# Retiming of the DVE-offloaded exp tiles in the first post-phase-A attention segment, and reordering of side work around the feed-forward steps

A Trainium2 kernel in raw Bass for eight cores, reviewed for correctness before it was run.

## The reference

~~~python
import numpy as np
import jax
import jax.numpy as jnp
def _softmax(x, axis=-1):
    return jax.nn.softmax(x, axis=axis)
def _gelu(x):
    return jax.nn.gelu(x, approximate=True)
def _silu(x):
    return jax.nn.silu(x)
def _sigmoid(x):
    return jax.nn.sigmoid(x)
def _layernorm(x, axis=-1, eps=1e-5):
    m = jnp.mean(x, axis=axis, keepdims=True)
    v = jnp.var(x, axis=axis, keepdims=True)
    return (x - m) / jnp.sqrt(v + eps)
def _scatter_add(tgt, idx, src, axis=0):
    return tgt.at[idx].add(src)
def _segment_sum(src, seg, n):
    return jax.ops.segment_sum(src, seg, n)
kernel_name = 'mk_seq_preln_d1_jaxref_1024_330d30'
def setup_inputs(seed: int = 0):
    np.random.seed(seed)
    _w = jnp.asarray
    def _L0_attn_setup():
        import jax, jax.numpy as jnp
        import numpy as np
        KEY_DIM = 64
        key = jax.random.key(seed)
        ks = jax.random.split(key, 5)
        B, N, D, H, K, V = (2, 2048, 1024, 16, 64, 64)
        scale = 0.02
        return {'x': jax.random.normal(ks[0], (B, N, D), dtype=jnp.float32), 'query_proj': jax.random.normal(ks[1], (H, K, D), dtype=jnp.float32) * scale, 'key_proj': jax.random.normal(ks[2], (D, K), dtype=jnp.float32) * scale, 'value_proj': jax.random.normal(ks[3], (D, V), dtype=jnp.float32) * scale, 'output_proj': jax.random.normal(ks[4], (D, H, V), dtype=jnp.float32) * scale}
    _L0_attn_in = _L0_attn_setup()
    def _L0_ffn_setup():
        import jax, jax.numpy as jnp
        import numpy as np
        D_MODEL = 1024
        M = 64
        INNER = 16
        key = jax.random.key(seed)
        ks = jax.random.split(key, 9)
        def init(k, shape, fan_in):
            bound = 1.0 / np.sqrt(fan_in)
            return jax.random.uniform(k, shape, jnp.float32, -bound, bound)
        x = jax.random.normal(ks[0], (16, 4096, D_MODEL), dtype=jnp.float32)
        Win = init(ks[1], (D_MODEL, M), D_MODEL)
        bin_ = init(ks[2], (M,), D_MODEL)
        W1 = init(ks[3], (M, INNER), 1)
        b1 = init(ks[4], (M, INNER), 1)
        W2 = init(ks[5], (M, INNER), INNER)
        b2 = init(ks[6], (M,), INNER)
        Wout = init(ks[7], (M, D_MODEL), M)
        bout = init(ks[8], (D_MODEL,), M)
        return {'x': x, 'Win': Win, 'bin_': bin_, 'W1': W1, 'b1': b1, 'W2': W2, 'b2': b2, 'Wout': Wout, 'bout': bout}
    _L0_ffn_in = _L0_ffn_setup()
    _d = {
        "L0_attn_x": _L0_attn_in["x"],
        "L0_attn_query_proj": _L0_attn_in["query_proj"],
        "L0_attn_key_proj": _L0_attn_in["key_proj"],
        "L0_attn_value_proj": _L0_attn_in["value_proj"],
        "L0_attn_output_proj": _L0_attn_in["output_proj"],
        "L0_ffn_Win": _L0_ffn_in["Win"],
        "L0_ffn_bin_": _L0_ffn_in["bin_"],
        "L0_ffn_W1": _L0_ffn_in["W1"],
        "L0_ffn_b1": _L0_ffn_in["b1"],
        "L0_ffn_W2": _L0_ffn_in["W2"],
        "L0_ffn_b2": _L0_ffn_in["b2"],
        "L0_ffn_Wout": _L0_ffn_in["Wout"],
        "L0_ffn_bout": _L0_ffn_in["bout"],
    }
    _x0 = _d["L0_attn_x"]
    _d["L0_attn_x"] = jax.random.normal(jax.random.fold_in(jax.random.key(seed), 1), (4, 4096, 1024), dtype=_x0.dtype)
    del _x0
    return _d
def reference(L0_attn_x, L0_attn_query_proj, L0_attn_key_proj, L0_attn_value_proj, L0_attn_output_proj, L0_ffn_Win, L0_ffn_bin_, L0_ffn_W1, L0_ffn_b1, L0_ffn_W2, L0_ffn_b2, L0_ffn_Wout, L0_ffn_bout):
    def _L0_attn_ref(x, query_proj, key_proj, value_proj, output_proj):
        import jax, jax.numpy as jnp
        import numpy as np
        KEY_DIM = 64
        B, D = (x.shape[0], x.shape[-1])
        r = x.reshape(B, -1, D)
        q = jnp.einsum('bnd,hkd->bnhk', r, query_proj)
        k = jnp.einsum('bmd,dk->bmk', r, key_proj)
        v = jnp.einsum('bmd,dv->bmv', r, value_proj)
        sim = jnp.einsum('bnhk,bmk->bnhm', q, k) / jnp.sqrt(jnp.asarray(KEY_DIM, dtype=r.dtype))
        attn = jax.nn.softmax(sim, axis=-1)
        o = jnp.einsum('bnhm,bmv->bnhv', attn, v)
        out = jnp.einsum('bnhv,dhv->bnd', o, output_proj)
        return out.reshape(x.shape)
    def _L0_ffn_ref(x, Win, bin_, W1, b1, W2, b2, Wout, bout):
        import jax, jax.numpy as jnp
        import numpy as np
        D_MODEL = 1024
        M = 64
        INNER = 16
        s = jnp.einsum('btd,dm->btm', x, Win) + bin_
        h = jax.nn.relu(s[..., None] * W1 + b1)
        g = jnp.einsum('btmh,mh->btm', h, W2) + b2
        out = jnp.einsum('btm,md->btd', g, Wout) + bout
        return out
    x = L0_attn_x
    x = x + _L0_attn_ref(_layernorm(x, axis=-1), L0_attn_query_proj, L0_attn_key_proj, L0_attn_value_proj, L0_attn_output_proj)
    x = x + _L0_ffn_ref(_layernorm(x, axis=-1), L0_ffn_Win, L0_ffn_bin_, L0_ffn_W1, L0_ffn_b1, L0_ffn_W2, L0_ffn_b2, L0_ffn_Wout, L0_ffn_bout)
    return x
~~~

## The kernel before

This version passed the check below.

Parts that the change does not touch are left out, as marked.

~~~python
import contextlib
import math
import numpy as np
import ml_dtypes
import concourse.bass as bass
import concourse.mybir as mybir
from concourse.bass_utils import run_bass_kernel_spmd
from concourse.alu_op_type import AluOpType as ALU
F32 = mybir.dt.float32
BF16 = mybir.dt.bfloat16
AF = mybir.ActivationFunctionType
D = 1024
DCH = 8
NOWN = 2048
NFULL = 4096
NHP = 8
NK = 4
NTW = 512
NTILES = 32
NSLAB = 8
OTILES = 16
EPS = 1e-5
NPT = 8
SEGS = [(0, hp, 4 * sl, 4 * sl + 4) for sl in range(2) for hp in range(4)]
SEGS += [(0, hp, 0, 8) for hp in range(4, NHP)]
SEGS += [(0, hp, 4 * sl, 4 * sl + 4) for sl in range(2, NSLAB) for hp in range(NHP)]
SEGS += [(k, hp, 0, 32) for k in range(1, NK) for hp in range(NHP)]
OFF = {1: [(8, 16), (24, 28)], 2: [(8, 16), (24, 28)], 3: [(8, 20)]}
OFFS = [[] if k == 0 else OFF[k] for k, _, _, _ in SEGS]
CHUNKS = [[c for c in range(a, b) if c not in dict(OFFS[s])] for s, (_, _, a, b) in enumerate(SEGS)]
OFF_TILES = [(s, o) for s in range(len(SEGS)) for o in range(len(OFFS[s]))]
OFF_NO = {t: j for j, t in enumerate(OFF_TILES)}
SEG_AT = [0]
for _c in CHUNKS:
    SEG_AT.append(SEG_AT[-1] + len(_c))
NG = SEG_AT[-1]
SEG_OF = [s for s in range(len(SEGS)) for _ in CHUNKS[s]]
NE = 4
SCORE_SCALE = 0.125 * math.log2(math.e) * 2.0 ** 23
POLY = (2.0441215200, 2.6636315355, -2.2010429926, 14.1465820490)
POLY_SHIFT = 6.207302235
LAST = NK - 1
GROUPS = [[4 * b + t for t in range(4)] for b in range(LAST)] + [[12, 13], [14, 15]]
GROUP_OF = {t: gi for gi, ts in enumerate(GROUPS) for t in ts}
def last_part(s):
    return SEGS[s][3] == 32
def queries_of(s):
    k, i, a, b = SEGS[s]
    return [("Q", k, c) for c in ([i] if k < LAST else [2 * (i % 4), 2 * (i % 4) + 1])]
def pv_at(s, r):
    d = 1 if SEGS[s][0] == 0 else 2
    if r < d:
        return []
    if r < 3 * d:
        return list(range(3 * (r - d), 3 * (r - d) + 3))
    return [2 * r, 2 * r + 1]
def phase_a_order():
    def slab(s):
        return [("tr", i, 0) for i in range(4 * s, 4 * s + 4)] + [("K", s, 0)]
    def q(k, *chunks):
        return [("Q", k, c) for c in chunks]
    tr = slab(1)
    o = [("V", 0, 0)] + q(0, 1) + tr[:1] + q(0, 2) + tr[1:2] + q(0, 3) + tr[2:3] + q(0, 4) + tr[3:]
    o += [("V", 1, 0)] + q(0, 5, 6, 7)
    for s in range(2, NSLAB):
        o += slab(s) + [("V", s, 0)]
    return o + q(1, *range(NHP))
QUERIES_IN = [[], [], [], [], [0, 1, 2], [3], [4, 5], [6, 7]]
def output_parts(b):
    op = [[("op", 4 * b + t, h) for h in range(2)] for t in range(4)]
    fo = [("fo", 4 * b + t, h) for t in range(4) for h in range(2)]
    return op + [[], [("s2", b, 0)], fo[0:4], fo[4:8]]
def later_order():
    o = []
    for p in range(24):
        k, i = 1 + p // NHP, p % NHP
        if i == 0:
            parts = output_parts(k - 1)
        if k < LAST:
            rest = [("Q", k + 1, c) for c in QUERIES_IN[i]] + parts[i]
        elif i < 4:
            rest = parts[2 * i] + parts[2 * i + 1]
        else:
            rest = [[("op", 12, 0), ("op", 12, 1), ("op", 13, 0), ("op", 13, 1)],
                    [("s2", 3, 0)],
                    [("fo", t, h) for t in (12, 13) for h in range(2)],
                    [("oq", t, h) for t in (14, 15) for h in range(2)]][i - 4]
        seg = len(SEGS) - 24 + p
        here = [("E", OFF_NO[seg, j], h) for j in range(p > 0, len(OFFS[seg])) for h in range(2)]
        ahead = [("E", OFF_NO[seg + 1, 0], h) for h in range(2)] if p < 23 and OFFS[seg + 1] else []
        o += here + rest[:1] + ahead + rest[1:]
    return o + [("ot", LAST, NHP - 1)]
USES = phase_a_order() + later_order()
USE_NO = {u: n for n, u in enumerate(USES)}
def slab_buf(s):
    return s if s < 4 else 4 if s % 2 == 0 else 0
def heads_moved(n):
    k = 8 * LAST
    return 16 * (n // 2 + 1) if n < k else 16 * (k // 2) + 32 * ((n - k) // 2 + 1)
class Dry:
    def wait_ge(self, *a, **k):
        return self
    then_inc = matmul = transpose = tensor_copy = tensor_scalar = tensor_tensor = wait_ge
    scalar_tensor_tensor = bn_stats = bn_aggr = wait_ge
SLOT = 92
FIRST_SLOT = 140
SCORES = 22
SWITCH = 20
HALF = 12
PIECE = 22
PE_LAG = 10
TR_LAG = 6
def pace(pe_side, dve_side):
    at = {}
    moves = []
    now = [-2]
    pe_lag = dve_lag = 0
    def note(name, value, later=0):
        at[name, value] = now[0] + later + (dve_lag / SLOT if name in ("sev", "exv", "nrm", "agg") else 0)
        if name in ("trd", "otd"):
            moves.append((name, value - 1))
    def ok(need, lag):
        return all(v <= 0 or at.get((name, v), 1 << 30) <= now[0] - lag for name, v in need)
    pe, dve = pe_side(Dry(), note), dve_side(Dry(), note)
    head = {"pe": next(pe), "dve": next(dve)}
    counts = {w: {} for w in ("pe_s", "pe_v", "pe", "dve_s", "dve_v", "dve")}
    def run(which, gen, where):
        counts[where][now[0]] = counts[where].get(now[0], 0) + 1
        head[which] = next(gen, None)
    def force(want, where):
        n = 0
        while not ok(want, -TR_LAG):
            mm = [("smd", v if name == "sev" else USE_NO["E", v - 1, 1] + 1)
                  for name, v in want if v > 0]
            if not ok(mm, 0) and ok(head["pe"], -TR_LAG):
                run("pe", pe, "pe" + where)
                n += 1
            else:
                assert head["dve"] is not None and ok(head["dve"][0], -TR_LAG), (now, head)
                run("dve", dve, "dve" + where)
        return n
    for g in range(-2, NG + 1):
        now[0] = g
        slot = SLOT if g >= 16 else FIRST_SLOT
        forced = 0
        if g + 2 < NG:
            s = SEG_OF[g + 2]
            mc = CHUNKS[s][g + 2 - SEG_AT[s]]
            want = [("sev", USE_NO.get(q, -1) + 1) for q in queries_of(s)]
            want.append(("sev", USE_NO.get(("K", mc // 4, 0), -1) + 1))
            if g == -2:
                want.append(("sev", USE_NO["V", 0, 0] + 1))
            forced += force(want, "_s")
        ends = [s for s in range(len(SEGS)) if g == SEG_AT[s + 1]]
        for s in ends:
            if last_part(s):
                note("onr", 8 * SEGS[s][0] + SEGS[s][1] + 1)
                note("otd", 8 * SEGS[s][0] + SEGS[s][1] + 1, TR_LAG)
            dve_lag += 110 if last_part(s) else 75
        if g < 0 or g >= NG:
            continue
        s = SEG_OF[g]
        halves = pv_at(s, g - SEG_AT[s])
        want = [("sev", USE_NO["V", CHUNKS[s][h // 2] // 4, 0] + 1) for h in halves]
        off = [o for o, (_, r) in enumerate(OFFS[s]) if r == g - SEG_AT[s]]
        j = OFF_NO[s, off[0]] + 1 if off else 0
        forced += force(want + [("exv", j)], "_v")
        if off:
            note("epv", j)
        pe_lag = min(pe_lag + PIECE * forced, PE_LAG)
        t = SCORES + HALF * (len(halves) + 2 * len(off)) + (SWITCH if halves or forced else 0)
        switch = 0 if halves or forced else SWITCH
        while head["pe"] is not None and ok(head["pe"], 1):
            if pe_lag + t + switch + PIECE - slot > PE_LAG:
                break
            run("pe", pe, "pe")
            t += switch + PIECE
            switch = 0
        pe_lag = max(0, pe_lag + t - slot)
        room = slot + (20 if g + 1 in SEG_AT else 115)
        while head["dve"] is not None and ok(head["dve"][0], 1) and dve_lag + head["dve"][1] <= room:
            dve_lag += head["dve"][1]
            run("dve", dve, "dve")
        dve_lag = max(0, dve_lag - slot)
    return counts, moves
def build_nc():
    nc = bass.Bass("TRN2", target_bir_lowering=False)
    x_own = nc.dram_tensor("x_own", [NOWN, D], F32, kind="ExternalInput").ap()
    x_oth = nc.dram_tensor("x_oth", [NOWN, D], F32, kind="ExternalInput").ap()
    wq_d = nc.dram_tensor("wq", [NHP, 128, DCH * 128], F32, kind="ExternalInput").ap()
    wk_d = nc.dram_tensor("wk", [128, DCH * 64], F32, kind="ExternalInput").ap()
    wv_d = nc.dram_tensor("wv", [128, DCH * 64], F32, kind="ExternalInput").ap()
    wp_d = nc.dram_tensor("wp", [128, DCH * D], F32, kind="ExternalInput").ap()
    win_d = nc.dram_tensor("win2", [128, DCH * 128], F32, kind="ExternalInput").ap()
    wout_d = nc.dram_tensor("wout2", [128, D], F32, kind="ExternalInput").ap()
    w1p_d = nc.dram_tensor("w1p", [128, 8], F32, kind="ExternalInput").ap()
    b1p_d = nc.dram_tensor("b1p", [128, 8], F32, kind="ExternalInput").ap()
    w2p_d = nc.dram_tensor("w2p", [128, 8], F32, kind="ExternalInput").ap()
    bin2_d = nc.dram_tensor("bin2", [128, 1], F32, kind="ExternalInput").ap()
    b2h_d = nc.dram_tensor("b2h", [128, 1], F32, kind="ExternalInput").ap()
    bout_d = nc.dram_tensor("boutbc", [128, D], F32, kind="ExternalInput").ap()
    ident_d = nc.dram_tensor("ident", [128, 128], BF16, kind="ExternalInput").ap()
    out_d = nc.dram_tensor("out", [NOWN, D], F32, kind="ExternalOutput").ap()
    xo_r = x_own.rearrange("(t p) d -> t p d", p=128)
    xt_r = x_oth.rearrange("(t p) d -> t p d", p=128)
    out_r = out_d.rearrange("(t p) d -> t p d", p=128)
    def xtile(i):
        return xo_r[i] if i < OTILES else xt_r[i - OTILES]
    st = contextlib.ExitStack()
    with st:
        def sbuf(name, shape, dt):
            return st.enter_context(nc.sbuf_tensor(name, shape, dt))
        def psum(name, shape):
            return st.enter_context(nc.psum_tensor(name, shape, F32))
        def sem(name):
            return st.enter_context(nc.semaphore("sem_" + name))
        wqb = sbuf("wqb", [128, NHP, DCH, 128], BF16)
        xtra = sbuf("xtra", [128, 4, D], F32)
        wpb = xtra[:, :, :].rearrange("p t d -> p (t d)").bitcast(BF16).rearrange("p (c d) -> p c d", d=D)
        wkb = sbuf("wkb", [128, DCH, 128], BF16)
        wvb = sbuf("wvb", [128, DCH, 64], BF16)
        winb = sbuf("winb", [128, DCH, 128], BF16)
        woutb = sbuf("woutb", [128, D], BF16)
        identb = sbuf("identb", [128, 128], BF16)
        boutbc = sbuf("boutbc_s", [128, D], F32)
        ones1 = sbuf("ones1", [1, 128], F32)
        w1p = sbuf("w1p_s", [128, 8], F32)
        b1p = sbuf("b1p_s", [128, 8], F32)
        b1adj = sbuf("b1adj", [128, 8], F32)
        w2p = sbuf("w2p_s", [128, 8], F32)
        bin2 = sbuf("bin2_s", [128, 1], F32)
        b2h = sbuf("b2h_s", [128, 1], F32)
        mhalf = sbuf("mhalf", [128, 1], F32)
        lnst = sbuf("lnst", [128, 4, 12], F32)
        lnmv = sbuf("lnmv", [128, 4, 2], F32)
        lnve = sbuf("lnve", [128, 4, 1], F32)
        rstd = sbuf("rstd", [128, 4, 1], F32)
        k2t = sbuf("k2t", [128, NFULL], BF16)
        vab = sbuf("vab", [128, 32, 65], BF16)
        r1t = sbuf("r1t", [128, 5, DCH, NTW], BF16)
        qt = sbuf("qt", [128, 2, NHP, NTW], BF16)
        ot = sbuf("ot", [128, 2, NHP, NTW], BF16)
        ptu = sbuf("ptu", [128, NPT, 1024], BF16)
        xbuf = sbuf("xbuf", [128, 4, D], F32)
        r1u = sbuf("r1u", [128, 4, D], BF16)
        oacc = sbuf("oacc", [128, NHP, 2, 260], F32)
        zrec = sbuf("zrec", [128, 2, 2, 4, 1], F32)
        on = sbuf("on", [128, 2, 4, 128], BF16)
        g2b = sbuf("g2b", [128, NTW], BF16)
        s2sb = sbuf("s2sb", [128, NTW], F32)[:, :]
        hz = [sbuf(f"hz{q}", [128, NTW], F32)[:, :] for q in range(2)]
        hr = [sbuf(f"hr{q}", [128, NTW], F32)[:, :] for q in range(2)]
        gacc = [sbuf(f"gacc{q}", [128, NTW], F32)[:, :] for q in range(2)]
        zt = [hz[0][:, 0:256], hz[0][:, 256:512], hz[1][:, 0:256], hz[1][:, 256:512]]
        warm = sbuf("warm", [128, 1], F32)
        r2t = r1t[:, 4]
        peb = r1t[:, 0].rearrange("p c t -> p (c t)").rearrange("p (n x) -> p n x", n=NE)
        etmp = oacc[:, :, :, :].rearrange("p a b c -> p (a b c)")
        ez, em, eu, ew = (etmp[:, 1024 * i:1024 * (i + 1)] for i in range(4))
        ez_i, em_i = ez.bitcast(mybir.dt.int32), em.bitcast(mybir.dt.int32)
        sps = [psum("spa", [128, 1024]), psum("spb", [128, 1024])]
        obk = psum("ob", [128, 1024])
        side = [psum("sda", [128, NTW]), psum("sdb", [128, NTW])]
        osum = obk[:, :].rearrange("p (h x) -> p h x", h=2)[:, :, 0:260]
        idl = sem("ident_load")
        small = sem("small_loads")
        xl = [sem(f"xload{q}") for q in range(4)]
        xol = [sem(f"xload_pool{q}") for q in range(4)]
        xtl = [sem(f"xtra_load{q}") for q in range(4)]
        wkl, wvl, wpl, winl, woutl = (sem(n + "_load") for n in ("wk", "wv", "wp", "win", "wout"))
        wql = [sem(f"wq_load{c}") for c in range(NHP)]
        boutl = sem("bout_load")
        ost = [sem(f"ostore{q}") for q in range(4)]
        pset = sem("pool_set")
        wset = sem("warm_set")
        veps = sem("var_eps")
        rsd = sem("rstd_set")
        bad = sem("bout_added")
        b1s = sem("b1adj_set")
        bns = sem("bn_stats")
        agg = sem("ln_aggr")
        nrm = sem("normed")
        sev = sem("side_evac")
        oev = sem("o_evac")
        rcp = sem("z_recip")
        onr = sem("o_normed")
        ffn = sem("ffn_op")
        gac = sem("g_accum")
        g2c = sem("g2_cast")
        pol = sem("poly_step")
        exv = sem("exped_by_dve")
# ... lines 292 to 337 left out
        def pe_side(te, note):
            for n, (kind, a, b) in enumerate(USES):
# ... lines 340 to 387 left out
                elif kind == "E":
# ... lines 389 to 392 left out
                    wait_ev(te, need)
                    c = OFFS[seg][o][0]
                    r = te.matmul(bank[:], k2t[64 * b:64 * b + 64, c * 128:(c + 1) * 128],
                                  queries(SEGS[seg][0], SEGS[seg][1], b), start=True, stop=True)
                elif kind == "ot":
                    yield [free, ("onr", 8 * a + b + 1)]
# ... lines 399 to 403 left out
                elif kind in ("op", "oq"):
# ... lines 405 to 413 left out
                    for c in range(heads):
                        if c:
                            yield []
                        r = te.matmul(bank[:], ot[:, blk % 2, c, t * 128:(t + 1) * 128],
                                      wpb[:, c, b * 512:(b + 1) * 512],
                                      start=(c == 0), stop=(c == heads - 1))
                elif kind == "s2":
                    li = NTILES + GROUPS[a][-1]
                    yield [free, ("trd", li + 1)]
# ... lines 423 to 427 left out
                    for j in range(DCH):
                        if j:
                            yield []
                        w = 128 * len(GROUPS[a])
                        r = te.matmul(bank[:, 0:w], winb[:, j, :], r2t[:, j, 0:w],
                                      start=(j == 0), stop=(j == DCH - 1))
# ... lines 434 to 444 left out
        def pv_half(te, s, h):
            k, hp, a, b = SEGS[s]
            n = len(CHUNKS[s])
            i, hd = h // 2, h % 2
            g = SEG_AT[s] + i
# ... lines 450 to 456 left out
        def pv_off(te, s, o):
            j = OFF_NO[s, o]
            te.wait_ge(exv, j + 1)
            for hd in range(2):
                for c in range(4):
                    r = te.matmul(osum[:, hd, c * 65:(c + 1) * 65],
                                  peb[:, j % NE, hd * 512 + c * 128:hd * 512 + (c + 1) * 128],
                                  vab[:, OFFS[s][o][0], :], start=False, stop=False, skip_group_check=True)
            r.then_inc(epv, 1)
        def ln_stats_a(v, li):
# ... lines 467 to 489 left out
        def dve_side(v, note):
            stats = norms = 4
            late = []
            for n, (kind, a, b) in enumerate(USES):
                ahead = [u[1] for u in USES[n:n + 4] if u[0] == "tr" and n]
                while ahead and stats <= ahead[-1]:
                    yield [], 70
                    ln_stats_a(v, stats)
# ... lines 498 to 500 left out
                    note("agg", stats)
                ahead = [u[1] for u in USES[n:n + 2] if u[0] == "tr" and n]
                while ahead and norms <= ahead[-1]:
                    yield [("agg", norms + 1)], 82
                    ln_norm(v, norms)
# ... lines 506 to 535 left out
                elif kind in ("op", "oq"):
# ... lines 537 to 540 left out
                    v.tensor_tensor(xh, xh, bank[:], op=ALU.add).then_inc(sev, 1)
                elif kind == "s2":
                    w = 128 * len(GROUPS[a])
                    v.tensor_copy(s2sb[:, 0:w], bank[:, 0:w]).then_inc(sev, 1)
                else:
# ... lines 546 to 555 left out
                if kind == "E" and b == 1:
# ... lines 557 to 576 left out
                    note("exv", j + 1)
                if late:
                    li = late.pop()
                    yield [("agg", li + 1)], 82
                    ln_norm(v, li)
                    note("trd", li + 1, TR_LAG)
                if kind == "op" and b == 1:
# ... lines 584 to 589 left out
                    note("agg", li + 1)
                    if USES[n + 1][0] != "s2":
                        late.append(li)
                    else:
                        yield [("agg", li + 1)], 82
                        ln_norm(v, li)
                        note("trd", li + 1, TR_LAG)
                if kind == "s2":
                    f = 16 * a
                    v.wait_ge(sev, n + 1)
# ... lines 600 to 628 left out
        def _(te):
# ... lines 630 to 664 left out
            for g in range(-2, NG):
# ... lines 666 to 669 left out
                if g + 2 < NG:
                    s = SEG_OF[g + 2]
                    k, hp, a, b = SEGS[s]
                    r = g + 2 - SEG_AT[s]
                    if r == 0 and s > 0:
# ... lines 675 to 690 left out
                if g >= 0:
                    s = SEG_OF[g]
                    k, hp, a, b = SEGS[s]
                    for h in pv_at(s, g - SEG_AT[s]):
                        if h == 0 and s > 0:
                            before = SEGS[s - 1]
                            if before[0] == 0:
                                te.wait_ge(oev, s)
# ... lines 699 to 702 left out
                        pv_half(te, s, h)
                    for o, (_, r) in enumerate(OFFS[s]):
                        if r == g - SEG_AT[s]:
                            pv_off(te, s, o)
# ... lines 707 to 733 left out
            r.then_inc(s2t, 1)
            te.wait_ge(g2c, len(GROUPS))
            for t in GROUPS[-1]:
                for h in range(2):
# ... lines 738 to 740 left out
        def o_out(v, s):
            k, hp, a, b = SEGS[s]
            v.wait_ge(pvd, s + 1)
            if k == 0:
# ... lines 745 to 910 left out
        def _(e):
# ... lines 912 to 931 left out
            for kind, n in moves:
# ... lines 933 to 937 left out
                if t == GROUPS[GROUP_OF[t]][0]:
                    wait_ev(e, USE_NO["s2", GROUP_OF[t] - 1, 0] if t else USE_NO["V", 6, 0])
                tile_transpose(e, n, r2t[:, :, t % 4 * 128:t % 4 * 128 + 128])
            for n, t in enumerate(GROUPS[-1]):
# ... lines 942 to 945 left out
_NC_CACHE = {}
def _get_nc():
    if "nc" not in _NC_CACHE:
        _NC_CACHE["nc"] = build_nc()
    return _NC_CACHE["nc"]
# ... lines 951 to 1001 left out
~~~

## The change

The first segment of query block 1 follows phase A directly, when the Vector engine is still behind, so its two offloaded score tiles (chunks 8 and 24) are consumed later: at positions 25 and 29 instead of 16 and 28. This gives the Vector engine more time to exponentiate them before the tensor engine needs them. In the last block, the offload work for the next segment is also placed ahead of an `s2` or `fo` step that opens a segment's side work. That fills the wait for the transposes or the feed-forward chain with useful work.

~~~diff
--- before.py
+++ after.py
@@ -26,8 +26,9 @@
 SEGS += [(0, hp, 4 * sl, 4 * sl + 4) for sl in range(2, NSLAB) for hp in range(NHP)]
 SEGS += [(k, hp, 0, 32) for k in range(1, NK) for hp in range(NHP)]
 OFF = {1: [(8, 16), (24, 28)], 2: [(8, 16), (24, 28)], 3: [(8, 20)]}
 OFFS = [[] if k == 0 else OFF[k] for k, _, _, _ in SEGS]
+OFFS[len(SEGS) - 24] = [(8, 25), (24, 29)]
 CHUNKS = [[c for c in range(a, b) if c not in dict(OFFS[s])] for s, (_, _, a, b) in enumerate(SEGS)]
 OFF_TILES = [(s, o) for s in range(len(SEGS)) for o in range(len(OFFS[s]))]
 OFF_NO = {t: j for j, t in enumerate(OFF_TILES)}
 SEG_AT = [0]
@@ -87,9 +88,10 @@
                     [("oq", t, h) for t in (14, 15) for h in range(2)]][i - 4]
         seg = len(SEGS) - 24 + p
         here = [("E", OFF_NO[seg, j], h) for j in range(p > 0, len(OFFS[seg])) for h in range(2)]
         ahead = [("E", OFF_NO[seg + 1, 0], h) for h in range(2)] if p < 23 and OFFS[seg + 1] else []
-        o += here + rest[:1] + ahead + rest[1:]
+        late = rest[0][0] not in ("s2", "fo")
+        o += here + rest[:late] + ahead + rest[late:]
     return o + [("ot", LAST, NHP - 1)]
 USES = phase_a_order() + later_order()
 USE_NO = {u: n for n, u in enumerate(USES)}
 def slab_buf(s):
~~~

## The check

The check is the build for the chip, then a run in the instruction-level simulator with its race detector on. The run must end, and the outputs must be finite and agree with the reference within bounds. The ways it can end:

A. it passes
B. a data race: two accesses to the same memory (SBUF, PSUM or DRAM) that nothing orders, a PSUM bank conflict among them
C. a semaphore race: a wait that different increments can meet, or an increment or clear that is not ordered with a wait and can change what the wait sees
D. deadlock or hang: instructions wait on each other for ever, whether the build finds the cycle, the simulator stops, or the run times out
E. NaN or inf turns up in an output or on the way
F. wrong values: finite, but they differ from the reference by more than the check allows
G. a read of memory that was never written or still holds another tile's data, or an access out of bounds
H. the build refuses the kernel: no space, an operand or instruction that the hardware rules do not allow, or a check of the builder such as low-precision accumulation
I. the chip stops the program with an error

## The review, before the run

**Segment arithmetic.** `SEGS` holds 8 + 4 + 48 + 24 = 84 entries, so `OFFS[len(SEGS) - 24]` is segment 60, `(1, 0, 0, 32)`. `CHUNKS[60]` drops chunks 8 and 24, leaving 30 chunks at positions 0 to 29. The new entry `(24, 29)` is therefore the segment's last position. Until now no offload sat there: 28 was used of 30 positions, and 20 of 31.

**Accumulator `osum` (PSUM `obk`): least trust.** PE writes it in `pv_half` and `pv_off`. DVE reads it in `o_out`, behind `v.wait_ge(pvd, s + 1)`.
- At position 29, `pv_at(60, 29)` gives `[58, 59]`, the last two of 60 halves. The loop issues `pv_half` for both, and only afterwards `pv_off(te, s, o)`.
- `pv_off` is shown whole. Its eight matmuls into `osum` end with `r.then_inc(epv, 1)`, and it never raises `pvd`.
- The main loop keeps no handle from `pv_half`, and `for o, (_, r) in enumerate(OFFS[s])` rebinds `r` to a position. The increment of `pvd` therefore almost certainly sits in the hidden end of `pv_half`, on the last half, which is what `n = len(CHUNKS[s])` would serve.
- With position 28, the halves at 29 followed `pv_off`. The Trainium skill's TensorE page says matmuls complete in program order, so `pvd` covered the offloaded tile.
- Now `pvd` reaches 61 when half 59 completes, and eight matmuls into both banks of `osum` are still to come. PE may also still be stalled in `te.wait_ge(exv, j + 1)`.
- `o_out(60)` may then read `osum` while those matmuls write. No visible wait orders them. `exv` runs from DVE to PE. `epv` matters to DVE only when a `peb` slot is reused, and tiles 0 to 3 need no such wait.
- The next segment's wait at `h == 0` protects only later writes.
- This is an unordered PSUM write and read in the same banks. The skill's PSUM page describes such an overlap as a collision error with bad data. If the values escaped the detector, chunk 24 could be missing from the sums.

What could rescue it is hidden code that delays `pvd` when an offload shares the last position. Nothing shown suggests this.

**`peb` slots.** Tile numbers keep their order and `NE = 4`. Tiles 0 and 1 are consumed in segment 60. Tile 4 reuses slot 0 only in segment 61's side work, after `epv` 1 at position 25. Safe.

**`exv` counts.** Consumption order is 0 (position 25), 1 (29), then 2 and 3 in segment 61. The order ascends and matches production. `pace` forces the same two tiles, only later, so its assertion has no new cause to fire.

**`oacc` scratch and `r1t[:, 0]`.** The `E` steps of segment 60 keep their place in `USES` and are only forced later, so they do not run earlier over phase A data. Safe.

**The `late` slice.** `rest` is never empty, and the boolean works as slice bound 0 or 1. It is false only in the last block, for `i` = 2, 3, 5 and 6. There `here` is empty, so the pair of `E` steps goes first.

**Normalisation before `s2`.** The last `op` is now followed by `E`, so `USES[n + 1][0] != "s2"` selects `late.append(li)`. `if late:` normalises that tile after the first `E` half, before `s2` on DVE. PE's `s2` waits on `trd`, which does not depend on that `s2`. Blocks 1 and 2 already use this path. No cycle found.

**Side banks and transpose order.** `USE_NO` and the `sev` counts are regenerated from `USES`. `moves` comes from the same dry run that orders DVE. Safe.

**Numerics and shapes.** The same chunks get the same exp, and the order of summation changes only slightly. Shapes and dtypes are unchanged.

Chances: A 0.17, B 0.70, C 0.02, D 0.03, E 0.01, F 0.04, G 0.01, H 0.02, I 0.00.

Forecast: B.

## The result

The version failed with a data race.

~~~text
PsumBankConflict: PSUM bank conflict (core 0): PE WRITE(ob) and the earlier DVE READ(ob) both use PSUM bank 4, partitions 0-31, and nothing orders them: the earlier instruction is DVE instruction #283 and engine PE is only synchronized with DVE instructions through #282. Two engines may not access one 2048-byte PSUM bank within the same 32-partition quadrant at the same time, reads included and whether or not their bytes overlap (here partitions 0-127 on DVE and 0-127 on PE): the bank is one single-ported RAM per partition and the hardware does not arbitrate. On trn2 the NEFF runs to completion and NRT reports TRAINIUM_NC_ERROR_TYPE_PSUM_COLLISION (NRT_EXEC_COMPLETED_WITH_ERR, code 1004), a colliding read can return corrupted data and a colliding Activation or DVE write is mostly dropped; measured for every pairing of a PE write, an Activation read or write and a DVE read or write in one block, clean across quadrants and across banks. Order the two with a semaphore wait, or put them on different banks. (neuron-cc's scheduler fences such pairs, in a pass concourse does not run; Tile serializes the accesses to each PSUM bank.)
Prior Instruction I-13773 : DVE Reciprocal out=[dt.float32@zrec_set:[[16, 128], [1, 8]]] in=[dt.float32@ob_set+64:[[1024, 128], [512, 2], [65, 4]]]  update:S[sem_z_recip]++1
Current Instruction I-4236 :  PE Matmult out=[dt.float32@ob_set:[[1024, 128], [1, 65]]] in=[dt.bfloat16@vab_set+1560:[[2080, 128], [1, 65]], dt.bfloat16@r1t_set+1024:[[20480, 128], [1, 128]]] start_tensor_calc=False stop_tensor_calc=False tile_size=(128, 128) tile_position=(0, 0) 
~~~

## The repair

A later version passed the same check. Against the failing version:

~~~diff
--- before.py
+++ after.py
@@ -21,19 +21,19 @@
 OTILES = 16
 EPS = 1e-5
 NPT = 8
 SEGS = [(0, hp, 4 * sl, 4 * sl + 4) for sl in range(2) for hp in range(4)]
 SEGS += [(0, hp, 0, 8) for hp in range(4, NHP)]
 SEGS += [(0, hp, 4 * sl, 4 * sl + 4) for sl in range(2, NSLAB) for hp in range(NHP)]
 SEGS += [(k, hp, 0, 32) for k in range(1, NK) for hp in range(NHP)]
 OFF = {1: [(8, 16), (24, 28)], 2: [(8, 16), (24, 28)], 3: [(8, 20)]}
 OFFS = [[] if k == 0 else OFF[k] for k, _, _, _ in SEGS]
-OFFS[len(SEGS) - 24] = [(8, 25), (24, 29)]
+OFFS[len(SEGS) - 24] = [(8, 25), (24, 28)]
 CHUNKS = [[c for c in range(a, b) if c not in dict(OFFS[s])] for s, (_, _, a, b) in enumerate(SEGS)]
 OFF_TILES = [(s, o) for s in range(len(SEGS)) for o in range(len(OFFS[s]))]
 OFF_NO = {t: j for j, t in enumerate(OFF_TILES)}
 SEG_AT = [0]
 for _c in CHUNKS:
     SEG_AT.append(SEG_AT[-1] + len(_c))
 NG = SEG_AT[-1]
 SEG_OF = [s for s in range(len(SEGS)) for _ in CHUNKS[s]]
 NE = 4
~~~

## Why

**The fault.** The line `OFFS[len(SEGS) - 24] = [(8, 25), (24, 29)]` puts an offloaded tile on the last position of a segment. `SEGS` has 8 + 4 + 48 + 24 = 84 entries, so the line addresses segment 60, `(1, 0, 0, 32)`. Two of its 32 chunks are offloaded, so positions run from 0 to 29.

At position 29, `pv_at` returns `[58, 59]`, the last two of 60 halves. The main loop issues `pv_half(te, s, h)` for both and only then reaches `pv_off(te, s, o)`. That function adds eight matmuls into `osum` and ends with `r.then_inc(epv, 1)`. It does not touch `pvd`.

On the Vector engine, `o_out` starts with `v.wait_ge(pvd, s + 1)`. The line that raises `pvd` is left out above. If it stands on the last half in `pv_half`, the wait is met when half 59 completes, with chunk 24 still to be added. The Vector engine may then read `osum` while, or before, the tensor engine writes it.

**The message fits number by number.**
- `ob` follows `spa` and `spb`, each 1024 fp32 or two banks, so the first half of `ob` is bank 4, as reported.
- The matmul reads `vab_set+1560`, and 1560 = 24 × 65, which is chunk 24.
- It reads `r1t_set+1024`, which is slot 1 of `peb` at `hd` 0 and `c` 0. It writes 65 columns at the start of `ob`. This is the first of the eight matmuls in `pv_off`.
- The reader is `DVE Reciprocal` at `ob_set+64` with `[512, 2], [65, 4]`. That is column 64 of each 65-column group, read from both banks, with an increment of `sem_z_recip`.

Segment 60 owns tiles 0 and 1, so its chunk 24 is tile 1 and sits in slot 1. Some later segments (62, 64 and so on) also put chunk 24 in slot 1, but at position 28, as in the version that passed.

The checker lists the reciprocal as the earlier instruction. In this run the normaliser was therefore read before chunk 24 had been added, so more than a shared bank is wrong.

**The repair.** The one changed line gives `(24, 28)`. At position 28 the loop issues halves 56 and 57, then `pv_off`. Halves 58 and 59 follow at position 29. Matmuls complete in program order, so an increment on the last half now covers the offloaded tile too. This cures the order and does not merely silence the checker.

The repaired version keeps `(8, 25)` and the `late` slice in `later_order`, and it passed. Neither of these causes the failure.

**Not settled.** The exact place of the `pvd` increment is inferred. Which wait brought the tensor engine up to DVE instruction #282 is not traced here. `te.wait_ge(exv, j + 1)` is one candidate.

## On a chip

Yes, it can do harm on a chip: the Trainium skill's PSUM page says an overlap of a tensor-engine write and a Vector read in one bank and quadrant raises the collision error and mostly returns wrong data to the reader. By the code, even without an exact overlap, an early read gives a normaliser that lacks chunk 24's 128 keys. Whether the two meet on a given run depends on timing, which was not run on hardware.

## The review in hindsight

The forecast and the cause were right. The deciding step was to count the positions and set the new offload against the last halves: "At position 29, `pv_at(60, 29)` gives `[58, 59]`, the last two of 60 halves." From there it followed the order inside one trip and saw that `pv_off` raises `epv` and never `pvd`.

The `pvd` increment was not in view. The review inferred its place from visible lines: no handle is kept from `pv_half`, and the `for o, (_, r)` loop rebinds `r`. It said that hidden code could overturn this. The tool's message agrees, naming chunk 24's first matmul against a read of `ob`. The review's clearance of the `late` slice and of `(8, 25)` also held, since the repaired version keeps both. No real flaw shows.

## What to carry to other kernels

When work is moved later in a schedule, compare its new position with the instruction that carries the "accumulation finished" increment; anything issued into that accumulator after it is outside the wait. Look first at the end positions of a segment, where a value that was safe by one step stops being so. In-order completion on the tensor engine lets the signal cover matmuls up to and including the one that carries it, and none issued after it.
